# Moving the last stage of the chunk's triangular inverse (last product, fourth factor, high/low split) from the end of the previous trip to the start of its own trip, on four engines

A Trainium2 kernel in raw Bass, reviewed for correctness before it was run.

## The reference

~~~python
import numpy as np
import jax
import jax.numpy as jnp
def _softmax(x, axis=-1):
    return jax.nn.softmax(x, axis=axis)
def _gelu(x):
    return jax.nn.gelu(x, approximate=True)
def _silu(x):
    return jax.nn.silu(x)
def _sigmoid(x):
    return jax.nn.sigmoid(x)
def _layernorm(x, axis=-1, eps=1e-05):
    m = jnp.mean(x, axis=axis, keepdims=True)
    v = jnp.var(x, axis=axis, keepdims=True)
    return (x - m) / jnp.sqrt(v + eps)
def _scatter_add(tgt, idx, src, axis=0):
    return tgt.at[idx].add(src)
def _segment_sum(src, seg, n):
    return jax.ops.segment_sum(src, seg, n)
kernel_name = 'mk_recurrent_d1_jaxref_r4_e6d03b'
def setup_inputs(seed: int=0):
    np.random.seed(seed)
    _w = jnp.asarray
    def _L0_attn_setup():
        import jax, jax.numpy as jnp
        import numpy as np
        B, S, D = (8, 512, 256)
        key = jax.random.key(seed)
        k1, k2, k3, k4 = jax.random.split(key, 4)
        x = jax.random.normal(k1, (B, S, D), dtype=jnp.float32)
        W0 = jax.random.normal(k2, (D, D), dtype=jnp.float32) / jnp.sqrt(jnp.float32(D))
        Wkv = jax.random.normal(k3, (2 * D, D), dtype=jnp.float32) / jnp.sqrt(jnp.float32(D))
        bkv = jax.random.normal(k4, (2 * D,), dtype=jnp.float32) * 0.01
        eta = jnp.float32(0.1)
        return {'x': x, 'W0': W0, 'Wkv': Wkv, 'bkv': bkv, 'eta': eta}
    _L0_attn_in = _L0_attn_setup()
    def _L0_ffn_setup():
        import jax, jax.numpy as jnp
        import numpy as np
        HIDDEN = 256
        NUM_EXPERTS = 16
        TOP_K = 6
        EPS = 1e-10
        key = jax.random.key(seed)
        k1, k2, k3, k4 = jax.random.split(key, 4)
        tokens = jax.random.normal(k1, (4, 512, HIDDEN), dtype=jnp.float32)
        bound = 1.0 / np.sqrt(HIDDEN)
        router_w = jax.random.uniform(k2, (NUM_EXPERTS, HIDDEN), jnp.float32, -bound, bound)
        router_b = jax.random.uniform(k3, (NUM_EXPERTS,), jnp.float32, -bound, bound)
        expert_w = jax.random.normal(k4, (NUM_EXPERTS, HIDDEN, HIDDEN), dtype=jnp.float32) / np.sqrt(HIDDEN)
        return {'tokens': tokens, 'router_w': router_w, 'router_b': router_b, 'expert_w': expert_w}
    _L0_ffn_in = _L0_ffn_setup()
    _d = {'L0_attn_x': _L0_attn_in['x'], 'L0_attn_W0': _L0_attn_in['W0'], 'L0_attn_Wkv': _L0_attn_in['Wkv'], 'L0_attn_bkv': _L0_attn_in['bkv'], 'L0_attn_eta': _L0_attn_in['eta'], 'L0_ffn_router_w': _L0_ffn_in['router_w'], 'L0_ffn_router_b': _L0_ffn_in['router_b'], 'L0_ffn_expert_w': _L0_ffn_in['expert_w']}
    _x0 = _d['L0_attn_x']
    _d['L0_attn_x'] = jax.random.normal(jax.random.fold_in(jax.random.key(seed), 1), (8, 1024, 256), dtype=_x0.dtype)
    del _x0
    return _d
def reference(L0_attn_x, L0_attn_W0, L0_attn_Wkv, L0_attn_bkv, L0_attn_eta, L0_ffn_router_w, L0_ffn_router_b, L0_ffn_expert_w):
    def _L0_attn_ref(x, W0, Wkv, bkv, eta):
        import jax, jax.numpy as jnp
        import numpy as np
        B, S, D = (8, 512, 256)
        b, s, d = x.shape
        v = jnp.einsum('bsd,ed->bse', x, Wkv[d:, :]) + bkv[d:]
        scale = 2.0 / (b * d)
        def step(W, inp):
            xt, vt = inp
            y = xt @ W.T
            err = y - vt
            gW = scale * (err.T @ xt)
            return (W - eta * gW, y)
        xs = jnp.swapaxes(x, 0, 1)
        vs = jnp.swapaxes(v, 0, 1)
        _, ys = jax.lax.scan(step, W0, (xs, vs))
        return jnp.swapaxes(ys, 0, 1)
    def _L0_ffn_ref(tokens, router_w, router_b, expert_w):
        import jax, jax.numpy as jnp
        import numpy as np
        HIDDEN = 256
        NUM_EXPERTS = 16
        TOP_K = 6
        EPS = 1e-10
        B, S, H = tokens.shape
        E = expert_w.shape[0]
        T = B * S
        logits = jnp.einsum('bsh,eh->bse', tokens, router_w) + router_b
        probs = jax.nn.softmax(logits, axis=-1)
        top_p, top_i = jax.lax.top_k(probs, TOP_K)
        top_p = top_p / (jnp.sum(top_p, axis=-1, keepdims=True) + EPS)
        x = tokens.reshape(T, H)
        flat_i = top_i.reshape(T, TOP_K)
        flat_p = top_p.reshape(T, TOP_K)
        gate = jnp.zeros((T, E), dtype=flat_p.dtype)
        gate = gate.at[jnp.arange(T)[:, None], flat_i].add(flat_p)
        acc = jnp.maximum(jnp.sum(gate, axis=-1), EPS)
        out = jnp.zeros_like(x)
        for e in range(E):
            out = out + x @ expert_w[e] * gate[:, e:e + 1]
        out = (out / acc[:, None]).reshape(B, S, H)
        out = out + EPS * jnp.sum(top_p, axis=-1, keepdims=True)
        return out
    x = L0_attn_x
    xn = _layernorm(x, axis=-1)
    s = _L0_attn_ref(xn, L0_attn_W0, L0_attn_Wkv, L0_attn_bkv, L0_attn_eta)
    g = _silu(_L0_ffn_ref(xn, L0_ffn_router_w, L0_ffn_router_b, L0_ffn_expert_w))
    x = x + s * g
    return x
_drawn_inputs = setup_inputs
def setup_inputs(seed=0):
    import zlib
    import numpy as np
    out = dict(_drawn_inputs(seed))
    spreads = {}
    factors = {'L0_attn_bkv': 200.0}
    for name, (base, spread) in spreads.items():
        noise = np.random.default_rng([zlib.crc32(name.encode()), seed]).standard_normal(out[name].shape)
        drawn = base * np.exp(spread * noise) if base else spread * noise
        out[name] = jnp.asarray(drawn.astype(out[name].dtype))
    for name, factor in factors.items():
        out[name] = (out[name] * factor).astype(out[name].dtype)
    return out
~~~

## The kernel before

This version passed the check below.

Parts that the change does not touch are left out, as marked.

~~~python
import concourse.bass as bass
from concourse import mybir
from contextlib import ExitStack
FP32 = mybir.dt.float32
FP16 = mybir.dt.float16
FP32R = mybir.dt.float32r
INT32 = mybir.dt.int32
ALU = mybir.AluOpType
ACT = mybir.ActivationFunctionType
AX = mybir.AxisListType
ALL_ADD = bass.bass_isa.ReduceOp.add
P = 128
BATCH, STEPS, D = 8, 1024, 256
CHUNK_STEPS = P // BATCH
CHUNKS = STEPS // CHUNK_STEPS
HALVES = D // P
EXPERTS, TOP_K = 16, 6
GROUPS = EXPERTS // 2
EXPERT_BANKS = 4
LN_EPS, EPS = 1e-5, 1e-10
VR = D + EXPERTS
X_SCALE = 256.0
W_TOP = 16384.0
W_LOTS = 8
FIRST_LOTS = 2
LOT = EXPERTS // W_LOTS
POOL_LOTS = (3, 5, 7)
DVE_LOTS = tuple(n for n in range(W_LOTS) if n not in POOL_LOTS)
HEAD = 3
FIRST, LAST = 2, 4
ACT_GROUPS = (1, 5)
DVE_GROUPS = tuple(g for g in range(GROUPS) if g not in ACT_GROUPS)
ZS = 2 * len(DVE_GROUPS)
PS = 2 * len(ACT_GROUPS)
MAGIC = 0x5F3759DF
EXPONENT = 0x7F800000
def program(nc, x_in, w0t_in, wvr_in, expert_in, b_in, rb_in, eta_in, out):
    ctx = ExitStack()
    with ctx:
        def sb(name, shape, dt=FP32):
            return ctx.enter_context(nc.sbuf_tensor(name, shape, dt))
        def pb(name, shape):
            return ctx.enter_context(nc.psum_tensor(name, shape, FP32))
        def sem(name):
            return ctx.enter_context(nc.semaphore(name))
# ... lines 46 to 216 left out
        ROUTE, STAT, NEWTON = 15, 5, 13
        def past(k, n):
            return not isinstance(k, int) or k >= n
        def in_loop(eng, body):
# ... lines 221 to 225 left out
            for k in range(CHUNKS - LAST, CHUNKS):
                body(k, k % 2)
        def exists(k):
            return not isinstance(k, int) or k < CHUNKS
        def load_lot(eng, n):
# ... lines 231 to 247 left out
        def _(pool):
# ... lines 249 to 282 left out
                    pool.wait_ge(newton, base + (4 * n + 3))
                    nc.gpsimd.tensor_tensor(c, b, three_halves[:], ALU.add).then_inc(newton, 1)
                    pool.wait_ge(newton, base + (4 * n + 4))
                    if n == 2 and past(k, 2):
                        pool.wait_ge(xn_ready, k - 1)
                    nc.gpsimd.tensor_tensor(rs[n + 1][:, r, :], guess, c, ALU.mult).then_inc(newton, 1)
                    if n < 2:
                        pool.wait_ge(newton, base + (4 * n + 5))
            pool.wait_ge(const_ready, 6)
            newton_steps(0, 0)
            def z_total(k, r):
                pool.wait_ge(z_step, ZS * (k + 1))
                nc.gpsimd.tensor_tensor(zeo[:], zacc[:, r, 0, :], zacc[:, r, 1, :], ALU.add).then_inc(z_sum, 1)
                pool.wait_ge(part_sum, 3 * (k + 1))
                pool.wait_ge(z_sum, 2 * k + 1)
                if past(k, 2):
                    pool.wait_ge(th_ready, k - 1)
                nc.gpsimd.tensor_tensor(z[:, r, :], zeo[:], parts[:], ALU.add).then_inc(z_sum, 1)
            def silu_of(k, r):
                pool.wait_ge(th_ready, k + 1)
                nc.gpsimd.tensor_tensor(zt[:], z[:, r, :], th[:, r, :], ALU.mult).then_inc(zt_ready, 1)
                pool.wait_ge(zt_ready, k + 1)
                if past(k, 2):
                    pool.wait_ge(sg_ready, k - 1)
                nc.gpsimd.tensor_tensor(silu2[:, r, :], z[:, r, :], zt[:], ALU.add).then_inc(silu_ready, 1)
            def low_xr(k):
                pool.wait_ge(xr_high, k + 1)
                if past(k, 1):
                    pool.wait_ge(mem_done, k)
                nc.gpsimd.tensor_tensor(xr_lo[:], xt[:], xr_hi[:].bitcast(FP32), ALU.subtract).then_inc(xr_low, 1)
            def low_inverse(k):
                pool.wait_ge(s0_high, k + 1)
                if past(k, 1):
                    pool.wait_ge(err_done, k)
                nc.gpsimd.tensor_tensor(s0_lo[:], s0[:], s0_hi[:].bitcast(FP32), ALU.subtract).then_inc(s0_low, 1)
            def low_rows(k, r):
                pool.wait_ge(rows_high, k + 1)
                nc.gpsimd.tensor_tensor(xn_lo[:], xn[:, r, :], xn_hi[:].bitcast(FP32),
                                        ALU.subtract).then_inc(rows_low, 1)
            def low_lot(n):
                pool.wait_ge(lot_is_scaled, n + 1)
                lot = slice(POOL_LOTS[n] * LOT, (POOL_LOTS[n] + 1) * LOT)
                nc.gpsimd.tensor_tensor(w_lo[:, :, lot, :].rearrange("p h e d -> p h (e d)"),
                                        w_raw[:, :, lot, :].rearrange("p h e d -> p h (e d)"),
                                        w_hi[:, :, lot, :].rearrange("p h e d -> p h (e d)"),
                                        ALU.subtract).then_inc(pool_low_ready, 1)
            def result(k, r):
                pool.wait_ge(sg_ready, k + 1)
                nc.gpsimd.tensor_tensor(x_all[:, k, :], sg[:, r, :], x_all[:, k, :],
                                        ALU.add).then_inc(out_ready, 1)
            def body(k, r):
                low_rows(k, r)
                if not past(k, 1):
                    all_squares(8, 10)
                if past(k, 1):
                    z_total(k - 1, 1 - r)
                    silu_of(k - 1, 1 - r)
                if not past(k, 1):
                    low_lot(0)
                pool.wait_ge(err_ready, k + 1)
                pool.wait_ge(v_ready, k + 1)
                if past(k, 2):
                    pool.wait_ge(sg_ready, k - 1)
                nc.gpsimd.tensor_tensor(y[:, r, :], err[:, r, :], v[:, r, :], ALU.add).then_inc(y_ready, 1)
                if exists(k + 1):
                    low_xr(k + 1)
                if not past(k, 1):
                    low_lot(1)
                pool.wait_ge(part_step, PS * k + 2)
                if past(k, 1):
                    pool.wait_ge(part_sum, 3 * k)
                nc.gpsimd.tensor_tensor(psum01[:], part[:, r, 0, :], part[:, r, 1, :],
                                        ALU.add).then_inc(part_sum, 1)
                if past(k, 1):
                    result(k - 1, 1 - r)
                else:
                    low_lot(2)
                if exists(k + 3):
                    newton_steps(k + 3, 1 - r)
                pool.wait_ge(part_step, PS * k + 4)
                nc.gpsimd.tensor_tensor(psum23[:], part[:, r, 2, :], part[:, r, 3, :],
                                        ALU.add).then_inc(part_sum, 1)
                pool.wait_ge(part_sum, 3 * k + 2)
                if past(k, 1):
                    pool.wait_ge(z_sum, 2 * k)
                nc.gpsimd.tensor_tensor(parts[:], psum01[:], psum23[:], ALU.add).then_inc(part_sum, 1)
                if exists(k + 1):
                    low_inverse(k + 1)
            all_squares(2, 4)
            newton_steps(1, 1)
            low_xr(0)
            all_squares(4, 6)
            newton_steps(2, 0)
            all_squares(6, 8)
            low_inverse(0)
            in_loop(pool, body)
        @block.scalar
        def _(act):
            act.dma_start(vr_raw[:], wvr_in).then_inc(vr_loaded, 16)
            act.dma_start(state[:], w0t_in).then_inc(small_loaded, 16)
            act.dma_start(b_row[:], b_in.broadcast_to([P, D])).then_inc(small_loaded, 16)
            act.dma_start(rb_row[:], rb_in.broadcast_to([P, EXPERTS])).then_inc(small_loaded, 16)
            act.dma_start(eta[:], eta_in.broadcast_to([P, 1])).then_inc(small_loaded, 16)
            for n in range(FIRST_LOTS):
                load_lot(act, n)
            def high_parts(k, r):
                act.wait_ge(transposed, k + 1)
                if past(k, 2):
                    act.wait_ge(group_done[EXPERT_BANKS - 1], 2 * (k - 1))
                nc.scalar.activation(xt_hi[:, r, :, :], t_bank[:, :, 0:P], ACT.Copy,
                                     scale=X_SCALE).then_inc(xh_ready, 1)
            def transposed_out(k):
                if past(k, 1):
                    act.wait_ge(xr_low, k)
                nc.scalar.activation(xt[:], t_bank[:, :, 0:P], ACT.Copy).then_inc(xt_ready, 1)
            def high_xr(k):
                if past(k, 1):
                    act.wait_ge(mem_done, k)
                    act.wait_ge(xr_low, k)
                act.wait_ge(xt_ready, k + 1)
                nc.scalar.activation(xr_hi[:], xt[:], ACT.Copy).then_inc(xr_high, 1)
            def high_rows(k, r):
                if past(k, 1):
                    act.wait_ge(grad_done, k)
                    act.wait_ge(rows_low, k)
                act.wait_ge(xn_ready, k + 1)
                nc.scalar.activation(xn_hi[:], xn[:, r, :], ACT.Copy).then_inc(rows_high, 1)
            def high_inverse(k):
                act.wait_ge(s0_ready, k + 1)
                if past(k, 1):
                    act.wait_ge(s0_low, k)
                    act.wait_ge(err_done, k)
                nc.scalar.activation(s0_hi[:], s0[:], ACT.Copy).then_inc(s0_high, 1)
            def high_residual(k):
                act.wait_ge(resid_ready, k + 1)
                if past(k, 1):
                    act.wait_ge(err_done, k)
                nc.scalar.activation(resid_hi[:], resid[:], ACT.Copy).then_inc(resid_high, 1)
            def err_out(k, r):
                act.wait_ge(err_done, k + 1)
                if past(k, 2):
                    act.wait_ge(y_ready, k - 1)
                nc.scalar.activation(err[:, r, :], mem_bank[:, D:2 * D], ACT.Copy).then_inc(err_ready, 1)
                if past(k, 1):
                    act.wait_ge(err_low, k)
                nc.scalar.activation(err_hi[:], mem_bank[:, D:2 * D], ACT.Copy).then_inc(err_high, 1)
# ... lines 429 to 455 left out
                nc.scalar.activation(n8[:, 0:64], inv_bank[:, 0, 0:64], ACT.Copy).then_inc(n8_ready, 1)
            def exponent(k, r):
                act.wait_ge(route, ROUTE * k + 3)
                nc.scalar.activation(ex[:, r, 0:EXPERTS], logit[:, r, :], ACT.Exp, bias=neg_max[:, r, :],
                                     accum_out=ex_sum[:, r, :]).then_inc(ex_ready, 1)
            def tanh_of(k, r):
                act.wait_ge(z_sum, 2 * (k + 1))
                if past(k, 2):
                    act.wait_ge(silu_ready, k - 1)
                nc.scalar.activation(th[:, r, :], z[:, r, :], ACT.Tanh, scale=0.5).then_inc(th_ready, 1)
            def lot_squares(n):
                act.wait_ge(w_loaded[n], 16)
                lot = slice(n * LOT, (n + 1) * LOT)
                nc.scalar.activation(w_lo[:, :, lot, :].rearrange("p h e d -> p h (e d)"),
                                     w_raw[:, :, lot, :].rearrange("p h e d -> p h (e d)"), ACT.Square,
                                     accum_out=squares_p[:, 2 + n:3 + n]).then_inc(squares_ready, 1)
            def lot_high(n):
                act.wait_ge(scale_ready, min(2 + n // 2, 4))
                lot = slice(n * LOT, (n + 1) * LOT)
                nc.scalar.activation(w_hi[:, :, lot, :].rearrange("p h e d -> p h (e d)"),
                                     w_raw[:, :, lot, :].rearrange("p h e d -> p h (e d)"), ACT.Copy,
                                     scale=scale[:, 2 + n:3 + n]).then_inc(hi_ready, 1)
            def lot_scaled(n):
                act.wait_ge(scale_ready, min(2 + n // 2, 4))
                act.wait_ge(hi_ready, 3 + n)
                lot = slice(n * LOT, (n + 1) * LOT)
                flat = w_raw[:, :, lot, :].rearrange("p h e d -> p h (e d)")
                nc.scalar.activation(flat, flat, ACT.Copy, scale=scale[:, 2 + n:3 + n]).then_inc(lot_is_scaled, 1)
            act.wait_ge(vr_loaded, 16)
            nc.scalar.activation(vr_lo[:, :, 0:D], vr_raw[:, :, 0:D], ACT.Square,
                                 accum_out=squares_p[:, 0:1]).then_inc(squares_ready, 1)
            nc.scalar.activation(vr_lo[:, :, D:VR], vr_raw[:, :, D:VR], ACT.Square,
                                 accum_out=squares_p[:, 1:2]).then_inc(squares_ready, 1)
            act.wait_ge(scale_ready, 1)
            nc.scalar.activation(vr_hi[:, :, 0:D], vr_raw[:, :, 0:D], ACT.Copy, scale=scale[:, 0:1]).then_inc(hi_ready, 1)
            nc.scalar.activation(vr_hi[:, :, D:VR], vr_raw[:, :, D:VR], ACT.Copy,
                                 scale=scale[:, 1:2]).then_inc(hi_ready, 1)
            high_parts(0, 0)
            transposed_out(0)
            high_xr(0)
            for n in range(4):
                lot_squares(n)
            act.wait_ge(const_ready, 11)
            squares(0)
            lot_squares(4)
            fourths(0)
            exponent(0, 0)
            lot_high(0)
            eighth(0)
            lot_high(1)
            lot_squares(5)
            high_inverse(0)
            def body(k, r):
                if exists(k + 1):
                    high_parts(k + 1, 1 - r)
                if exists(k + 1):
                    transposed_out(k + 1)
                if not past(k, 1):
                    lot_squares(6)
                    lot_squares(7)
                high_residual(k)
                high_rows(k, r)
                if exists(k + 1):
                    high_xr(k + 1)
                if not past(k, 1):
                    lot_high(2)
                    lot_high(3)
                    lot_scaled(3)
                err_out(k, r)
                if past(k, 1):
                    tanh_of(k - 1, 1 - r)
                    group(k, r, 0)
                if exists(k + 1):
                    squares(k + 1)
                if past(k, 1):
                    if exists(k + 1):
                        exponent(k + 1, 1 - r)
                    high_state(k)
                    if exists(k + 1):
                        fourths(k + 1)
                else:
                    lot_high(4)
                    lot_high(5)
                    exponent(k + 1, 1 - r)
                    lot_scaled(5)
                    group(k, r, 0)
                    fourths(k + 1)
                    lot_high(6)
                    high_state(k)
                    lot_high(7)
                    lot_scaled(7)
                if exists(k + 1):
                    eighth(k + 1)
                group(k, r, 1)
                if exists(k + 1):
                    high_inverse(k + 1)
            in_loop(act, body)
            last = CHUNKS - 1
            tanh_of(last, last % 2)
        @block.vector
        def _(dve):
            def stats_waits(k):
                dve.wait_ge(x_loaded, 16 if isinstance(k, int) and k < HEAD else 16 * (k - (HEAD - 2)))
            def stats_first(k, r):
                nc.vector.bn_stats(stats[:, r, :], x_all[:, k, :]).then_inc(stat_step, 1)
            def stats_second_waits(k):
                if past(k, 2):
                    dve.wait_ge(xn_ready, k - 1)
                dve.wait_ge(stat_step, STAT * k + 1)
            def stats_second(k, r):
                nc.vector.bn_aggr(mv[:, r, :], stats[:, r, :]).then_inc(stat_step, 1)
            def guess_of(k, r):
                base = STAT * k
                dve.wait_ge(stat_step, base + 2)
                nc.vector.tensor_scalar(vare[:, r, :], mv[:, r, 1:2], LN_EPS, None, ALU.add).then_inc(stat_step, 1)
                dve.wait_ge(stat_step, base + 3)
                nc.vector.tensor_scalar(half_bits[:, r, :], vare[:, r, :].bitcast(INT32), 1, None,
                                        ALU.logical_shift_right).then_inc(stat_step, 1)
                dve.wait_ge(stat_step, base + 4)
                nc.vector.tensor_scalar(rs[0][:, r, :].bitcast(INT32), half_bits[:, r, :], -1.0, float(MAGIC),
                                        ALU.mult, ALU.add).then_inc(stat_step, 1)
            def stats_of(k, r):
                stats_waits(k)
                stats_first(k, r)
                stats_second_waits(k)
                stats_second(k, r)
                guess_of(k, r)
            def normalize(k, r):
                dve.wait_ge(newton, NEWTON * (k + 1))
                if past(k, 2):
                    dve.wait_ge(grad_done, k - 1)
                nc.vector.tensor_scalar(xn[:, r, :], x_all[:, k, :], mv[:, r, 0:1], rs[3][:, r, :],
                                        ALU.subtract, ALU.mult).then_inc(xn_ready, 1)
            steps = [0]
            def link(ins):
                steps[0] += 1
                ins.then_inc(setup_step, 1)
                dve.wait_ge(setup_step, steps[0])
            def scales_of(first, last):
                dve.wait_ge(all_ready, last // 2)
                c = slice(first, last)
                link(nc.vector.tensor_scalar(clamped[:, c], squares_all[:, c], 2.0 ** -40, None, ALU.max))
                link(nc.vector.tensor_scalar(halved[:, c], clamped[:, c].bitcast(INT32), 1, None,
                                             ALU.logical_shift_right))
                link(nc.vector.tensor_scalar(shifted[:, c], halved[:, c], float(129 << 22), None, ALU.add))
                link(nc.vector.tensor_scalar(power[:, c].bitcast(INT32), shifted[:, c], EXPONENT, None,
                                             ALU.bitwise_and))
# ... lines 603 to 691 left out
            def third_factor(k):
                dve.wait_ge(p8_done, k + 1)
                dve.wait_ge(n8_ready, k + 1)
                nc.vector.tensor_tensor(s0[0:96, 32:P], s0[0:96, 32:P], inv_bank[0:96, 2, 32:P], ALU.add).then_inc(s1_ready, 1)
            def fourth_factor(k):
                dve.wait_ge(s0_done, k + 1)
                nc.vector.tensor_tensor(s0[0:64, 64:P], s0[0:64, 64:P], inv_bank[0:64, 3, 64:P], ALU.add).then_inc(s0_ready, 1)
# ... lines 699 to 740 left out
                        nc.vector.scalar_tensor_tensor(out=zacc[:, r, j, :], in0=src, scalar=gate[:, r, e:e + 1],
                                                       in1=zacc[:, r, j, :], op0=ALU.mult,
                                                       op1=ALU.add).then_inc(z_step, 1)
            def gated(k, r):
                dve.wait_ge(silu_ready, k + 1)
                dve.wait_ge(y_ready, k + 1)
                if past(k, 2):
                    dve.wait_ge(out_ready, k - 1)
                nc.vector.scalar_tensor_tensor(out=sg[:, r, :], in0=silu2[:, r, :], scalar=half_unq[:],
                                               in1=y[:, r, :], op0=ALU.mult, op1=ALU.mult).then_inc(sg_ready, 1)
            for k in range(2):
                stats_of(k, k)
            dve.wait_ge(small_loaded, 64)
            link(nc.vector.tensor_scalar(neg_c[:], eta[:], -2.0 / (BATCH * D), None, ALU.mult))
            dve.wait_ge(const_ready, 3)
            link(nc.vector.tensor_scalar(c_pos[:], neg_c[:], -1.0 / X_SCALE ** 2, None, ALU.mult))
            scales_of(0, 2)
            normalize(0, 0)
            dve.wait_ge(scale_ready, 1)
            link(nc.vector.tensor_scalar(q[:], scale[:, 0:1], X_SCALE, None, ALU.mult))
            nc.vector.tensor_scalar(half_unq[:], unscale[:, 0:1], 0.5, None, ALU.mult)
            nc.vector.tensor_scalar(lower[:], lower[:], c_pos[:], None, ALU.mult).then_inc(mask_scaled, 1)
            nc.vector.tensor_scalar(upper[:], upper[:], c_pos[:], None, ALU.mult).then_inc(mask_scaled, 1)
            for n, c in ((0, slice(0, D)), (1, slice(D, VR))):
                dve.wait_ge(hi_ready, n + 1)
                nc.vector.scalar_tensor_tensor(out=vr_lo[:, :, c], in0=vr_raw[:, :, c], scalar=scale[:, n:n + 1],
                                               in1=vr_hi[:, :, c], op0=ALU.mult, op1=ALU.subtract).then_inc(lo_ready, 1)
            low_parts(0, 0)
            nc.vector.tensor_scalar(b_row[:], b_row[:], q[:], None, ALU.mult).then_inc(setup_step, 1)
            steps[0] += 1
            b_scaled = steps[0]
            dve.wait_ge(mask_scaled, 2)
            gram_out(0)
            first_factor(0)
            link(nc.vector.tensor_tensor(state[:], state[:], vr_raw[:, :, 0:D], ALU.subtract))
            scales_of(2, 4)
            dve.wait_ge(setup_step, b_scaled)
            logits_out(0, 0)
            top_logit_waits(0)
            link(nc.vector.tensor_scalar(state[:], state[:], q[:], None, ALU.mult))
            top_logit(0, 0)
            first_two_factors(0)
            nc.vector.tensor_copy(state_hi[:], state[:]).then_inc(state_high, 1)
            normalize(1, 1)
            stats_waits(2)
            stats_first(2, 0)
            stats_second_waits(2)
            third_factor(0)
            stats_second(2, 0)
            low_state(0)
            guess_of(2, 0)
            fourth_factor(0)
            lot_low(0)
            scales_of(4, 6)
            def body(k, r):
                nxt, nn, nnn = exists(k + 1), exists(k + 2), exists(k + 3)
                if nxt:
                    low_parts(k + 1, 1 - r)
                residual(k)
                low_residual(k)
                if past(k, 1):
                    group(k, r, 0)
                    if nnn:
                        stats_waits(k + 3)
                    if nxt:
                        gram_out(k + 1)
                        logits_out(k + 1, 1 - r)
                        first_factor(k + 1)
                        top_logit_waits(k + 1)
                    low_err(k, r)
                    if nxt:
                        top_logit(k + 1, 1 - r)
                else:
                    dve.wait_ge(ex_ready, 1)
                    lot_low(1)
                    top_gates(k, r)
                    gram_out(k + 1)
                    first_factor(k + 1)
                    scales_of(6, 10)
                    lot_low(2)
                    low_err(k, r)
                    lot_low(4)
                    gates_norm(k, r)
                    gates_scaled(k, r)
                    logits_out(k + 1, 1 - r)
                    top_logit_waits(k + 1)
                    stats_waits(k + 3)
                    top_logit(k + 1, 1 - r)
                if nnn:
                    stats_first(k + 3, 1 - r)
                    stats_second_waits(k + 3)
                if not past(k, 1):
                    first_gates()
                    group(k, r, 0)
                group(k, r, 1)
                if nnn:
                    stats_second(k + 3, 1 - r)
                update(k)
                if nnn:
                    guess_of(k + 3, 1 - r)
                if past(k, 1):
                    gated(k - 1, 1 - r)
                low_state(k + 1)
                if nxt:
                    first_two_factors(k + 1)
                    dve.wait_ge(ex_ready, k + 2)
                group(k, r, 2)
                if not past(k, 1):
                    lot_low(6)
                if nn:
                    normalize(k + 2, r)
                group(k, r, 3)
                if nxt:
                    top_gates(k + 1, 1 - r)
                    third_factor(k + 1)
                    gates_norm(k + 1, 1 - r)
                group(k, r, 4)
                if nxt:
                    fourth_factor(k + 1)
                    gates_scaled(k + 1, 1 - r)
                group(k, r, 5)
            in_loop(dve, body)
            k, r = CHUNKS - 1, (CHUNKS - 1) % 2
            dve.wait_ge(z_step, ZS * (k + 1))
            dve.wait_ge(z_sum, 2 * k)
            nc.vector.tensor_tensor(zeo[:], zacc[:, r, 0, :], zacc[:, r, 1, :], ALU.add).then_inc(z_sum, 1)
            dve.wait_ge(part_sum, 3 * (k + 1))
            dve.wait_ge(z_sum, 2 * k + 1)
            nc.vector.tensor_tensor(z[:, r, :], zeo[:], parts[:], ALU.add).then_inc(z_sum, 1)
            dve.wait_ge(th_ready, k + 1)
            dve.wait_ge(z_sum, 2 * k + 2)
            nc.vector.scalar_tensor_tensor(out=silu2[:, r, :], in0=th[:, r, :], scalar=1.0, in1=z[:, r, :],
                                           op0=ALU.add, op1=ALU.mult).then_inc(silu_ready, 1)
            gated(k, r)
            dve.wait_ge(sg_ready, k + 1)
            dve.wait_ge(out_ready, k)
            nc.vector.tensor_tensor(x_all[:, k, :], sg[:, r, :], x_all[:, k, :], ALU.add).then_inc(out_ready, 1)
        @block.tensor
        def _(pe):
            inv_flat = inv_bank[:].rearrange("p a b -> p (a b)")
            n2t_first_flat = n2t_first[:].rearrange("p a b -> p (a b)")
            def transposes(k, r):
                pe.wait_ge(xn_ready, k + 1)
                if past(k, 1):
                    pe.wait_ge(xl_ready, k)
                for h in range(HALVES):
                    last = nc.tensor.transpose(t_bank[:, h, 0:P], xn[:, r, h * P:(h + 1) * P], ident[:])
                last.then_inc(transposed, 1)
            def split_product(dst, r, hi, lo):
                for h in range(HALVES):
                    nc.tensor.matmul(dst, xt_hi[:, r, h, :], hi(h), start=(h == 0), stop=False)
                    nc.tensor.matmul(dst, xt_hi[:, r, h, :], lo(h), start=False, stop=False)
                for h in range(HALVES):
                    last = nc.tensor.matmul(dst, xt_lo[:, r, h, :], hi(h), start=False, stop=(h == HALVES - 1))
                return last
            def values_and_gram(k, r):
                pe.wait_ge(xh_ready, k + 1)
                pe.wait_ge(xl_ready, k + 1)
                if past(k, 1):
                    pe.wait_ge(v_ready, k)
                values, square = vr_bank[:, 0:VR], inv_bank[:, 0, :]
                hi, lo = xt_hi[:, r], xt_lo[:, r]
                for h in range(HALVES):
                    nc.tensor.matmul(values, hi[:, h, :], vr_hi[:, h, :], start=(h == 0), stop=False)
                    nc.tensor.matmul(square, hi[:, h, :], hi[:, h, :], start=(h == 0), stop=False)
                    nc.tensor.matmul(values, hi[:, h, :], vr_lo[:, h, :], start=False, stop=False)
                    nc.tensor.matmul(square, hi[:, h, :], lo[:, h, :], start=False, stop=False)
                for h in range(HALVES):
                    last_value = nc.tensor.matmul(values, lo[:, h, :], vr_hi[:, h, :], start=False, stop=(h == HALVES - 1))
                    last = nc.tensor.matmul(square, lo[:, h, :], hi[:, h, :], start=False, stop=(h == HALVES - 1))
# ... lines 911 to 922 left out
            def eighth(k):
# ... lines 924 to 926 left out
                nc.tensor.matmul(inv_bank[0:96, 2, 32:P], n4[:, 0:96], s0[:, 32:P], start=True, stop=True).then_inc(p8_done, 1)
            def last_product(k):
                pe.wait_ge(n8_ready, k + 1)
                pe.wait_ge(s1_ready, k + 1)
# ... lines 931 to 940 left out
                    nc.tensor.matmul(dst, xr_hi[:, h, :], state_hi[:, h, :], start=(h == 0), stop=False)
                    nc.tensor.matmul(dst, xr_hi[:, h, :], state_lo[:, h, :], start=False, stop=False)
                    last = nc.tensor.matmul(dst, xr_lo[:, h, :], state_hi[:, h, :], start=False,
                                            stop=(h == HALVES - 1))
                last.then_inc(mem_done, 1)
            def errors(k):
                pe.wait_ge(s0_high, k + 1)
                pe.wait_ge(s0_low, k + 1)
                pe.wait_ge(resid_high, k + 1)
                pe.wait_ge(resid_low, k + 1)
                dst = mem_bank[:, D:2 * D]
                nc.tensor.matmul(dst, s0_hi[:], resid_hi[:], start=True, stop=False)
                nc.tensor.matmul(dst, s0_hi[:], resid_lo[:], start=False, stop=False)
                nc.tensor.matmul(dst, s0_lo[:], resid_hi[:], start=False, stop=True).then_inc(err_done, 1)
            def gradient(k):
                pe.wait_ge(rows_high, k + 1)
                pe.wait_ge(rows_low, k + 1)
                pe.wait_ge(err_high, k + 1)
                pe.wait_ge(err_low, k + 1)
                for h in range(HALVES):
                    dst, rows = mem_bank[:, h * D:(h + 1) * D], slice(h * P, (h + 1) * P)
                    nc.tensor.matmul(dst, xn_hi[:, rows], err_hi[:], start=True, stop=False)
                    nc.tensor.matmul(dst, xn_hi[:, rows], err_lo[:], start=False, stop=False)
                    last = nc.tensor.matmul(dst, xn_lo[:, rows], err_hi[:], start=False, stop=True)
                last.then_inc(grad_done, 1)
            def experts(k, r, g):
                bank = g % EXPERT_BANKS
                if isinstance(k, int) and k == 0 and g < EXPERT_BANKS:
                    pass
                elif (g - EXPERT_BANKS) % GROUPS in ACT_GROUPS:
                    n = ACT_GROUPS.index((g - EXPERT_BANKS) % GROUPS)
                    pe.wait_ge(part_step, PS * (k if g >= EXPERT_BANKS else k - 1) + 2 * (n + 1))
                else:
                    n = DVE_GROUPS.index((g - EXPERT_BANKS) % GROUPS)
                    pe.wait_ge(z_step, ZS * (k if g >= EXPERT_BANKS else k - 1) + 2 * (n + 1))
                if isinstance(k, int) and k == 0:
                    pe.wait_ge(hi_ready, 3 + 2 * g // LOT)
                    if 2 * g // LOT in POOL_LOTS:
                        pe.wait_ge(pool_low_ready, POOL_LOTS.index(2 * g // LOT) + 1)
                    else:
                        pe.wait_ge(lo_ready, 3 + DVE_LOTS.index(2 * g // LOT))
                split_product(e_bank[bank][:], r, lambda h: w_hi[:, h, 2 * g:2 * g + 2, :],
                              lambda h: w_lo[:, h, 2 * g:2 * g + 2, :]).then_inc(group_done[bank], 1)
            pe.wait_ge(const_ready, 1)
            transposes(0, 0)
            pe.wait_ge(hi_ready, 2)
            pe.wait_ge(lo_ready, 2)
            values_and_gram(0, 0)
            squares(0)
            fourths(0)
            eighth(0)
            last_product(0)
            def body(k, r):
                more = exists(k + 1)
                if more:
                    transposes(k + 1, 1 - r)
                memory(k)
                experts(k, r, 0)
                if more:
                    values_and_gram(k + 1, 1 - r)
                experts(k, r, 1)
                errors(k)
                if more:
                    squares(k + 1)
                experts(k, r, 2)
                gradient(k)
                experts(k, r, 3)
                if more:
                    fourths(k + 1)
                experts(k, r, 4)
                experts(k, r, 5)
                if more:
                    eighth(k + 1)
                experts(k, r, 6)
                if more:
                    last_product(k + 1)
                experts(k, r, 7)
            in_loop(pe, body)
def kernel(L0_attn_x, L0_attn_W0, L0_attn_Wkv, L0_attn_bkv, L0_attn_eta, L0_ffn_router_w, L0_ffn_router_b,
           L0_ffn_expert_w):
    import numpy as np
    import concourse.bacc as bacc
    from concourse.bass_utils import run_bass_kernel_spmd
    def halves(w):
        return np.ascontiguousarray(np.asarray(w).reshape(HALVES, P, -1).transpose(1, 0, 2))
    x = np.asarray(L0_attn_x)
    wkv, bkv = np.asarray(L0_attn_Wkv), np.asarray(L0_attn_bkv)
    rows = x.transpose(1, 0, 2).reshape(CHUNKS, P, D).transpose(1, 0, 2)
    arrays = {
        "x_rows": np.ascontiguousarray(rows),
        "w0_t": halves(np.asarray(L0_attn_W0).T),
        "wv_router_t": halves(np.concatenate([wkv[D:].T, np.asarray(L0_ffn_router_w).T], axis=1)),
        "experts": np.ascontiguousarray(
            np.asarray(L0_ffn_expert_w).reshape(EXPERTS, HALVES, P, D).transpose(2, 1, 0, 3)),
        "bias_v": np.ascontiguousarray(bkv[D:].reshape(1, D)),
        "router_b": np.ascontiguousarray(np.asarray(L0_ffn_router_b).reshape(1, EXPERTS)),
        "eta_in": np.ascontiguousarray(np.asarray(L0_attn_eta).reshape(1, 1)),
    }
    nc = bacc.Bacc("TRN2", target_bir_lowering=False, num_devices=1)
    args = [nc.dram_tensor(n, a.shape, mybir.dt.from_np(a.dtype), kind="ExternalInput").ap()
            for n, a in arrays.items()]
    out = nc.dram_tensor("out_rows", (P, CHUNKS, D), FP32, kind="ExternalOutput").ap()
    program(nc, *args, out)
    result = run_bass_kernel_spmd(nc, [arrays], core_ids=[0])
    got = np.asarray(result.results[0]["out_rows"])
    return np.ascontiguousarray(got.transpose(1, 0, 2).reshape(STEPS, BATCH, D).transpose(1, 0, 2))
~~~

## The change

The inverse for chunk k is built as a product of factors. Its last step was finished at the tail of trip k-1, where the tensor, vector, scalar and pool engines each had to stop for a short dependent chain. The change runs `last_product`, `fourth_factor`, `high_inverse` and `low_inverse` for chunk k inside trip k, just after `memory(k)` and `residual(k)`. The prologue copies for chunk 0 and the `exists(k + 1)` guards go away, because each trip now handles its own chunk.

~~~diff
--- before.py
+++ after.py
@@ -330,8 +330,9 @@
                 pool.wait_ge(sg_ready, k + 1)
                 nc.gpsimd.tensor_tensor(x_all[:, k, :], sg[:, r, :], x_all[:, k, :],
                                         ALU.add).then_inc(out_ready, 1)
             def body(k, r):
+                low_inverse(k)
                 low_rows(k, r)
                 if not past(k, 1):
                     all_squares(8, 10)
                 if past(k, 1):
@@ -365,17 +366,14 @@
                 pool.wait_ge(part_sum, 3 * k + 2)
                 if past(k, 1):
                     pool.wait_ge(z_sum, 2 * k)
                 nc.gpsimd.tensor_tensor(parts[:], psum01[:], psum23[:], ALU.add).then_inc(part_sum, 1)
-                if exists(k + 1):
-                    low_inverse(k + 1)
             all_squares(2, 4)
             newton_steps(1, 1)
             low_xr(0)
             all_squares(4, 6)
             newton_steps(2, 0)
             all_squares(6, 8)
-            low_inverse(0)
             in_loop(pool, body)
         @block.scalar
         def _(act):
             act.dma_start(vr_raw[:], wvr_in).then_inc(vr_loaded, 16)
@@ -503,17 +501,17 @@
             lot_high(0)
             eighth(0)
             lot_high(1)
             lot_squares(5)
-            high_inverse(0)
             def body(k, r):
                 if exists(k + 1):
                     high_parts(k + 1, 1 - r)
                 if exists(k + 1):
                     transposed_out(k + 1)
                 if not past(k, 1):
                     lot_squares(6)
                     lot_squares(7)
+                high_inverse(k)
                 high_residual(k)
                 high_rows(k, r)
                 if exists(k + 1):
                     high_xr(k + 1)
@@ -546,10 +544,8 @@
                     lot_scaled(7)
                 if exists(k + 1):
                     eighth(k + 1)
                 group(k, r, 1)
-                if exists(k + 1):
-                    high_inverse(k + 1)
             in_loop(act, body)
             last = CHUNKS - 1
             tanh_of(last, last % 2)
         @block.vector
@@ -788,16 +784,16 @@
             third_factor(0)
             stats_second(2, 0)
             low_state(0)
             guess_of(2, 0)
-            fourth_factor(0)
             lot_low(0)
             scales_of(4, 6)
             def body(k, r):
                 nxt, nn, nnn = exists(k + 1), exists(k + 2), exists(k + 3)
                 if nxt:
                     low_parts(k + 1, 1 - r)
                 residual(k)
+                fourth_factor(k)
                 low_residual(k)
                 if past(k, 1):
                     group(k, r, 0)
                     if nnn:
@@ -855,9 +851,8 @@
                     third_factor(k + 1)
                     gates_norm(k + 1, 1 - r)
                 group(k, r, 4)
                 if nxt:
-                    fourth_factor(k + 1)
                     gates_scaled(k + 1, 1 - r)
                 group(k, r, 5)
             in_loop(dve, body)
             k, r = CHUNKS - 1, (CHUNKS - 1) % 2
@@ -988,14 +983,14 @@
             values_and_gram(0, 0)
             squares(0)
             fourths(0)
             eighth(0)
-            last_product(0)
             def body(k, r):
                 more = exists(k + 1)
                 if more:
                     transposes(k + 1, 1 - r)
                 memory(k)
+                last_product(k)
                 experts(k, r, 0)
                 if more:
                     values_and_gram(k + 1, 1 - r)
                 experts(k, r, 1)
@@ -1011,10 +1006,8 @@
                 experts(k, r, 5)
                 if more:
                     eighth(k + 1)
                 experts(k, r, 6)
-                if more:
-                    last_product(k + 1)
                 experts(k, r, 7)
             in_loop(pe, body)
 def kernel(L0_attn_x, L0_attn_W0, L0_attn_Wkv, L0_attn_bkv, L0_attn_eta, L0_ffn_router_w, L0_ffn_router_b,
            L0_ffn_expert_w):
~~~

## The check

The check is the build for the chip, then a run in the instruction-level simulator with its race detector on. The run must end, and the outputs must be finite and agree with the reference within bounds. The ways it can end:

A. it passes
B. a data race: two accesses to the same memory (SBUF, PSUM or DRAM) that nothing orders, a PSUM bank conflict among them
C. a semaphore race: a wait that different increments can meet, or an increment or clear that is not ordered with a wait and can change what the wait sees
D. deadlock or hang: instructions wait on each other for ever, whether the build finds the cycle, the simulator stops, or the run times out
E. NaN or inf turns up in an output or on the way
F. wrong values: finite, but they differ from the reference by more than the check allows
G. a read of memory that was never written or still holds another tile's data, or an access out of bounds
H. the build refuses the kernel: no space, an operand or instruction that the hardware rules do not allow, or a check of the builder such as low-precision accumulation
I. the chip stops the program with an error

## The review, before the run

**Counts.** `s0_done`, `s0_ready`, `s0_high` and `s0_low` each rise once per trip for k = 0..CHUNKS-1. The waits for k+1 therefore still match, including the last trip. The prologue and guarded copies were all removed, so nothing is counted twice.

**Deadlock.**
- PE `last_product(k)` needs `n8_ready` and `s1_ready` at k+1. ACT `eighth(k)` and DVE `third_factor(k)` supply them in trip k-1 or the prologue.
- DVE `fourth_factor(k)` follows `low_parts(k+1)` and `residual(k)`. These need `high_parts(k+1)` and `memory(k)`, each issued before its own engine (ACT, PE) waits on chunk k's `s0_ready` or `s0_high`.
- ACT `high_inverse(k)` comes after `high_parts(k+1)` and `transposed_out(k+1)`, so DVE is not starved.
- Pool `low_inverse(k)` waits only on `high_inverse(k)` and old errors.
- In trip 0, `all_squares(8, 10)` sits behind `low_inverse(0)`. ACT issues `lot_squares(6)` and `lot_squares(7)` before `high_inverse(0)`, and `scales_of(6, 10)` comes later on DVE. No cycle is found.

**SBUF reuse.**
- `s0_hi` and `s0_lo`: `err_done >= k` and `s0_low >= k` still guard the rewrite.
- `n8`: `eighth(k+1)` on ACT consumes a PE result issued after `last_product(k)`, so the old value has been read.
- `s0`: `errors(k)` still waits for `s0_high` and `s0_low`. Any rewrite of `s0` by the next chunk's factors already needed its own order against Pool in the old code.
- PE loses the early `n8_ready` wait before `transposes(k+2)`. `gradient(k)`, through `rows_high` and `err_high`, still puts ACT's `t_bank` reads first.

**PSUM `inv_bank`, the doubtful place.** The slices `inv_bank[:, 0, :]` to `inv_bank[.., 3, ..]` are four 128-column fp32 blocks. Together they make 512 fp32, one 2 KiB bank. The Trainium skill's PSUM page says two engines on one bank and quadrant collide even at disjoint columns, so bank order matters as much as byte order. The old code respects this: `third_factor` waits for `n8_ready` although it uses no `n8` data, which keeps the DVE read away from ACT's read of block 0.

`fourth_factor(k)` reads `inv_bank[0:64, 3, 64:P]` on DVE. The next PE writer is `values_and_gram(k+1)`, which writes `inv_bank[:, 0, :]` on all partitions. Its waits are `xh_ready >= k+2`, `xl_ready >= k+2` and `v_ready >= k+1`.

- **Before:** `fourth_factor(k)` ran in DVE trip k-1 and `low_parts(k+1)` opened trip k. The wait on `xl_ready` therefore implied that the bank read was over.
- **After:** the DVE order is `low_parts(k+1)`, `residual(k)`, `fourth_factor(k)`. `xl_ready` reaches k+2 before the read is issued.
- `v_ready` is no substitute. Its increment is not shown, but v(k) belongs in `logits_out(k)` (trip k-1) or `residual(k)`, both before `fourth_factor(k)`.
- `xh_ready` comes from ACT `high_parts(k+1)`, also earlier.

On PE, only `experts(k, r, 0)` stands between `last_product(k)` and `values_and_gram(k+1)`. For k > 0 its wait is `z_step >= ZS*(k-1) + 8`, a count from the previous chunk; for k = 0 it has no such wait. The first PE instruction that depends on `s0_ready` is `errors(k)`, two steps after the gram.

So from k = 0 on, a PE write and a DVE read of one bank in quadrants 0 and 1 have no order. The six 512-column expert matmuls take about 1.3 µs, while DVE still has `residual(k)` and the short add to do. The gap is only luck of timing. The bytes differ, so values would probably come out right; a detector that knows banks should object.

**Numerics, shapes, initialisation.** Operands and formulas are unchanged. `s0_hi`, `s0_lo` and block 3 are written before their readers.

**Least trusted:** `fourth_factor(k)` against `values_and_gram(k+1)` on `inv_bank`. The change passes only if the detector compares bytes alone or needs a real overlap in time.

Chances: A 18%, B 73%, C 2%, D 3%, E 0.5%, F 2%, G 0.5%, H 0.5%, I 0.5%.

Forecast: B

## The result

The version failed with a data race.

~~~text
PsumBankConflict: PSUM bank conflict (core 0): PE WRITE(inv_bank) and the earlier DVE READ(inv_bank) both use PSUM bank 2, partitions 0-31, and nothing orders them: the earlier instruction is DVE instruction #65 and engine PE is only synchronized with DVE instructions through #63. Two engines may not access one 2048-byte PSUM bank within the same 32-partition quadrant at the same time, reads included and whether or not their bytes overlap (here partitions 0-63 on DVE and 0-127 on PE): the bank is one single-ported RAM per partition and the hardware does not arbitrate. On trn2 the NEFF runs to completion and NRT reports TRAINIUM_NC_ERROR_TYPE_PSUM_COLLISION (NRT_EXEC_COMPLETED_WITH_ERR, code 1004), a colliding read can return corrupted data and a colliding Activation or DVE write is mostly dropped; measured for every pairing of a PE write, an Activation read or write and a DVE read or write in one block, clean across quadrants and across banks. Order the two with a semaphore wait, or put them on different banks. (neuron-cc's scheduler fences such pairs, in a pass concourse does not run; Tile serializes the accesses to each PSUM bank.)
Prior Instruction I-1306 : DVE TensorTensor wait:S[s0_done]>=1 out=[dt.float32@s0_set+64:[[128, 64], [1, 64]]] in=[dt.float32@s0_set+64:[[128, 64], [1, 64]], dt.float32@inv_bank_set+448:[[512, 64], [1, 64]]] op=AluOpType.add  update:S[s0_ready]++1
Current Instruction I-2370 :  PE Matmult out=[dt.float32@inv_bank_set:[[512, 128], [1, 128]]] in=[dt.float16@xt_hi_set+256:[[512, 128], [1, 128]], dt.float16@xt_hi_set+256:[[512, 128], [1, 128]]] start_tensor_calc=True stop_tensor_calc=False tile_size=(128, 128) tile_position=(0, 0) 
~~~

## The repair

A later version passed the same check. Against the failing version:

~~~diff
--- before.py
+++ after.py
@@ -785,20 +785,20 @@
             stats_second(2, 0)
             low_state(0)
             guess_of(2, 0)
             lot_low(0)
             scales_of(4, 6)
             def body(k, r):
                 nxt, nn, nnn = exists(k + 1), exists(k + 2), exists(k + 3)
                 if nxt:
                     low_parts(k + 1, 1 - r)
+                fourth_factor(k)
                 residual(k)
-                fourth_factor(k)
                 low_residual(k)
                 if past(k, 1):
                     group(k, r, 0)
                     if nnn:
                         stats_waits(k + 3)
                     if nxt:
                         gram_out(k + 1)
                         logits_out(k + 1, 1 - r)
                         first_factor(k + 1)
@@ -887,18 +887,19 @@
                     nc.tensor.matmul(dst, xt_hi[:, r, h, :], lo(h), start=False, stop=False)
                 for h in range(HALVES):
                     last = nc.tensor.matmul(dst, xt_lo[:, r, h, :], hi(h), start=False, stop=(h == HALVES - 1))
                 return last
             def values_and_gram(k, r):
                 pe.wait_ge(xh_ready, k + 1)
                 pe.wait_ge(xl_ready, k + 1)
                 if past(k, 1):
                     pe.wait_ge(v_ready, k)
+                    pe.wait_ge(s0_ready, k)
                 values, square = vr_bank[:, 0:VR], inv_bank[:, 0, :]
                 hi, lo = xt_hi[:, r], xt_lo[:, r]
                 for h in range(HALVES):
                     nc.tensor.matmul(values, hi[:, h, :], vr_hi[:, h, :], start=(h == 0), stop=False)
                     nc.tensor.matmul(square, hi[:, h, :], hi[:, h, :], start=(h == 0), stop=False)
                     nc.tensor.matmul(values, hi[:, h, :], vr_lo[:, h, :], start=False, stop=False)
                     nc.tensor.matmul(square, hi[:, h, :], lo[:, h, :], start=False, stop=False)
                 for h in range(HALVES):
                     last_value = nc.tensor.matmul(values, lo[:, h, :], vr_hi[:, h, :], start=False, stop=(h == HALVES - 1))
~~~

## Which parts matter

Each of these was run through the same check:

- only the part of the repair at lines 794 to 795 (from `residual(k)`) of the failing version: failed with a data race, as before
- only the part of the repair at lines 896 to 896 (from `values, square = vr_bank[:, 0:VR], inv_bank[:, 0, :]`) of the failing version: passed the check

## Why

**The fault.** The PSUM tensor `inv_bank` is read by the vector engine in `fourth_factor(k)` and written by the tensor engine in `values_and_gram(k+1)`. After the change nothing orders the two.

The two instructions in the message can be counted out.

- The read waits for `S[s0_done]>=1` and reads `inv_bank` at element 448, which is 3*128 + 64. That is `inv_bank[0:64, 3, 64:P]` in `fourth_factor(0)`, which now runs in trip 0.
- The write is a start matmul into `inv_bank` at offset 0 with both operands at `xt_hi` + 256, so r = 1 and h = 0. In trip 0 that is the `square` product of `values_and_gram(k + 1, 1 - r)`, for chunk 1.

The bytes are disjoint: columns 0 to 127 are written and 448 to 511 are read. Four 128-column fp32 blocks fill 2048 bytes, though, so both lie in one bank. The read covers partitions 0-63 and the write 0-127, and the message reports quadrant 0-31.

**How the order was lost.** In the new vector trip the sequence is `low_parts(k + 1, 1 - r)`, `residual(k)`, `fourth_factor(k)`. `values_and_gram(k+1)` waits on `xh_ready`, `xl_ready` and, past the first chunk, `v_ready`. The strongest of these reaches the vector queue only up to an instruction before `fourth_factor(k)`. The message says so in numbers: the read is DVE instruction #65, and PE is synchronized only through #63.

Before the change, `fourth_factor(k)` ran in the prologue or at the tail of trip k-1, ahead of the `low_parts(k+1)` that opens trip k. The wait on `xl_ready` then covered the bank read as a side effect. No wait was deleted from `values_and_gram`; moving the reader past the signalling instruction took the read out of what an existing one covers.

On the tensor engine only `last_product(k)` and `experts(k, r, 0)` stand between `memory(k)` and the gram. `last_product(k)` comes before the read, since the read waits for `s0_done`. `errors(k)`, the first step there that depends on `s0_ready` (through `s0_high`), comes after the gram.

**The repair.** The line that removes the fault is `pe.wait_ge(s0_ready, k)` in `values_and_gram`, and run alone it passed. Called with k+1, it waits for `s0_ready` at k+1, the increment carried by `fourth_factor(k)` itself, so the gram starts only after that read has completed. `fourth_factor` has one increment per chunk. The line sits under `past(k, 1)`, so chunk 0's gram in the prologue does not wait for it. This is a real cure: the producer of the conflict is waited on directly.

Putting `fourth_factor(k)` ahead of `residual(k)` does not matter for the race. Run alone it failed with a data race as before. It still follows `low_parts(k+1)`, so `xl_ready` still says nothing about it. Whether the move saves time is not shown.

**Not settled.** The message of that partial run is not printed, so that it names the same pair is likely but unseen. Placing `fourth_factor(k)` ahead of `low_parts(k+1)` should restore the old implied order; not run. The bodies of `low_parts` and `residual` are left out, so which instructions #63 and #64 are is not shown.

## On a chip

It could do harm on a chip when the matmul and the add overlap in time: the Trainium skill's PSUM page reports that a tensor-engine write and a vector-engine read in one bank and quadrant raise `PSUM_COLLISION` (status 1004), disjoint columns included, and that colliding reads mostly return wrong data. A spoiled read here would enter `s0` and so the errors and the state. Whether the two would overlap was not run; the expert matmuls in between may separate them.

## The review in hindsight

The forecast and the cause were right. The deciding step was to ask what `xl_ready` covers before and after the move: "`xl_ready` reaches k+2 before the read is issued." Treating the four blocks of `inv_bank` as one bank made that matter, and checking that `errors(k)` comes after the gram closed the other way out. The tool's pair is the one named, already in trip 0.

One statement is too mild: "The bytes differ, so values would probably come out right". Disjoint bytes do not protect a read that collides in time. The skill's PSUM page reports that colliding readers mostly get wrong data, and that disjoint columns collide too. It is the time between the two instructions, not the disjoint bytes, that could keep the values right.

## What to carry to other kernels

When an instruction is moved past another one on the same engine, list every wait elsewhere that is met by the instruction it passed, and ask whether that wait also covered the moved instruction. For PSUM, do this per bank and 32-partition quadrant, not per byte range. If the order was implied, one repair is a wait on the moved instruction's own semaphore, after checking that it closes no cycle: here that single wait passed, while moving the instruction only part of the way back still raced.
